# A change to a kernel

A Trainium2 kernel in raw Bass. Each change is traced through the code before it is run; then its result is given, and at the end why.

## The inputs

The reference program's inputs, by name, type and shape:

~~~text
x: float32 [8, 256, 144]
cond_1152: float32 [8, 144]
L0_cond_W_qkv: float32 [144, 432]
L0_cond_b_qkv: float32 [432]
L0_cond_W_proj: float32 [144, 144]
L0_cond_b_proj: float32 [144]
L0_cond_W_fc1: float32 [144, 576]
L0_cond_b_fc1: float32 [576]
L0_cond_W_fc2: float32 [576, 144]
L0_cond_b_fc2: float32 [144]
L0_cond_W_ada: float32 [144, 864]
L0_cond_b_ada: float32 [864]
L1_cond_P: float32 [144, 64]
L1_cond_W: float32 [2016, 144]
L1_cond_b: float32 [2016]
~~~

## The kernel

This version passes the check below. Parts that the changes do not touch are left out, as marked.

~~~python
from contextlib import ExitStack
import concourse.bass as bass
from concourse import mybir
F32 = mybir.dt.float32
BF16 = mybir.dt.bfloat16
ACT = mybir.ActivationFunctionType
ALU = mybir.AluOpType
AX = mybir.AxisListType
def cond_seq_program(nc, x, cond_t, w_qkv, w_rests, w_proj, w_fc1, w_fc2, w_ada, p_mat, p_t, w_rot, out):
    B, L, C = x.shape
    H = 16
    D = C // H
    FF = w_fc1.shape[1]
    R = p_mat.shape[1]
    NV = R * R
    VC = w_rot.shape[1]
    LT = L // 128
    NT = B * LT
    CB = C - 128
    QC = 96
    NQ = 2 * C // QC
    FC = FF // 128
    FL = FF - 128 * FC
    G = H // 4
    H2 = H // 2
    SR = 6 * CB + 3
    KS = 6 * D
    ATT_SCALE = float(D) ** -0.5
    ATT_EPS = 1e-6
# ... lines 30 to 38 stand in the diff
    PAIR_STEPS = 12
    ctx = ExitStack()
    with ctx:
        def sb(name, shape, dt=F32):
            return ctx.enter_context(nc.sbuf_tensor(name, shape, dt))
# ... lines 44 to 58 left out
        masks = wrest[:, 3 * C + FF:3 * C + FF + 2]
        whigh = sb("whigh", [SR, 3 * C + FF], BF16)
        wsum = sb("wsum", [SR, FF])
        wstack = sb("wstack", [SR, 3 * C + FF], BF16)
# ... lines 63 to 83 left out
        msr = sb("msr", [128, B, 4, CB])
# ... lines 85 to 115 left out
        xin = sb("xin", [128, NT, C])
# ... lines 117 to 129 left out
        hTa = sb("hTa", [128, 4, L])
        hTr = sb("hTr", [SR, 4, L], BF16)
# ... lines 132 to 139 stand in the diff
        nmT = sb("nmT", [2 * H2, 2, L], BF16)
        pex = sb("pex", [128, 4, 4, L])
        hTf = pex[0:CB + 1, 3, 0, :]
        oT = sb("oT", [128, 2, G // 2, L])
# ... lines 144 to 156 left out
        ps = [ps2[:, i, :] for i in range(2)]
# ... lines 158 to 165 left out
        def s(name):
            if name not in S:
                S[name] = sem(name)
            return S[name]
# ... lines 170 to 180 left out
        def await_fill(eng, name, b):
            bank, k = place[name, b]
            eng.wait_ge(s(f"bank{bank}_filled"), k + 1)
# ... lines 184 to 186 left out
        def await_drain(eng, name, b):
            bank, k = place[name, b]
            eng.wait_ge(s(f"bank{bank}_drained"), k + 1)
        def real(b):
            return 0 <= b < B
        A_FIRST, A_END = -2, B
        B_FIRST, B_LAST = -2, B + 1
        def chain_steps(t, n):
            at = PROLOGUE_STEPS + (t + 1) * NS + n
            return range(at, at + 1) if at < CHAIN else range(0)
# ... lines 197 to 203 stand in the diff
        for t, slots in ((EXPM, (7,)), (3, (3, 7)), (4, (3, 5, 7)), (5, (3, 5, 7)), (6, (3, 7)), (7, (3, 5, 7))):
# ... lines 205 to 216 stand in the diff
            mm = nc.tensor.matmul
# ... lines 218 to 238 left out
            def chain(steps):
                for i in steps:
                    if i < R - 1:
                        eliminate(i)
                    elif i < R - 1 + N_BASIS:
                        basis(i - (R - 1))
                    else:
                        reflect(i - (R - 1) - N_BASIS)
            def quarters(bank, a, b, cols, n, part):
                for i in range(4):
                    at = slice(cols + n * i, cols + n * i + n)
# ... lines 250 to 260 left out
            def modulation_columns(k):
                if k == 0:
                    pe.wait_ge(s("silu_ready"), 2)
                    pe.wait_ge(s("wada_first"), 32)
                silu_a, silu_b = siluT[:, 0, 0:B], siluT[0:CB + 1, 1, 0:B]
                for i in range(2):
                    at = C * (3 * k + i)
                    main = slice(4 * B * k + B * i, 4 * B * k + B * i + B)
                    last = project(st_bank[1][:, main], wada_a[:, at:at + 128], wada_b[:, at:at + 128], silu_a, silu_b)
                    if k == 0:
                        last = project(st_bank[1][0:CB, B * (2 + i):B * (3 + i)], wada_a[:, at + 128:at + C], wada_b[:, at + 128:at + C], silu_a, silu_b)
                last.then_inc(s("adaT_filled"), 1)
# ... lines 273 to 294 left out
            def times_square(bank):
                pe.wait_ge(s("qq_ready"), 2)
                m = claim(pe, bank, "e0", 0)
                for p in range(BP):
                    for e in range(2):
                        for half in (slice(0, R), slice(R, 2 * R)):
                            at = (2 * p + e) * R
                            last = mm(m[half, at:at + R], a2[half, p, :], qq[half, p, e, :], start=True, stop=True)
                filled(last, "e0", 0)
            def square(n, bank):
                pe.wait_ge(s("ef_ready"), n + 1)
                m = claim(pe, bank, "square", n)
                for p in range(BP):
                    for e in range(2):
                        for half in (slice(0, R), slice(R, 2 * R)):
                            at = (2 * p + e) * R
# ... lines 311 to 319 left out
            def transpose_h(n, bank):
                m = claim(pe, bank, "hT", n)
                pe.wait_ge(s("normed"), n + 1)
                for lt in range(LT):
                    last = tr(m[:, 128 * lt:128 * lt + 128], hb[:, n % 2, lt, 0:128], ident[:, :])
                if n < 1:
                    filled(last, "hT", n)
                    for lt in range(LT):
                        last = tr(ps[1][0:CB, 128 * lt:128 * lt + 128], hb[:, n % 2, lt, 128:C], ident[:, :])
                    last.then_inc(s("hTf_filled"), 1)
                    return
                if n == 1:
                    pe.wait_ge(s("identb_ready"), 1)
                pe.wait_ge(s("h_parts"), n)
                for lt in range(LT):
                    last = tr(m[0:SR, L + 64 * lt:L + 64 * lt + 64].bitcast(BF16), hr[:, n % 2, lt, :], identb[:, :])
                filled(last, "hT", n)
            def qk(name, chunks, b, bank, part=None):
                if part in (None, 0):
                    await_drain(pe, "hT", b)
                    claim(pe, bank, name, b)
                    if b < 1:
                        pe.wait_ge(s("hTf_ready"), 1)
                        pe.wait_ge(s("wqkv_loaded"), 32)
                m = shared[bank]
                for c in chunks:
                    cols = slice(QC * c, QC * c + QC)
                    if b < 1:
                        last = project(m[0:QC, (c % 2) * L:(c % 2) * L + L], wqkv_a[:, cols], wqkv_b[:, cols], hTa[:, 0, :], hTf)
                        continue
                    last = project(m[0:QC, (c % 2) * L:(c % 2) * L + L], wqkv_a[:, cols], wqkv_r[:, cols], hTa[:, b % 4, :], hTr[:, b % 4, :])
                if part in (None, 1):
                    filled(last, name, b)
            def values(b, bank):
                m = claim(pe, bank, "values", b)
                for lt in range(LT):
                    rows = slice(128 * lt, 128 * lt + 128)
                    if b < 1:
                        last = project(m[:, C * lt:C * lt + C], hTa[:, 0, rows], hTf[:, rows], wqkv_a[:, 2 * C:3 * C], wqkv_b[:, 2 * C:3 * C])
                        continue
                    last = project(m[:, C * lt:C * lt + C], hTa[:, b % 4, rows], hTr[:, b % 4, rows], wqkv_a[:, 2 * C:3 * C], wqkv_r[:, 2 * C:3 * C])
                filled(last, "values", b)
# ... lines 362 to 368 stand in the diff
                for i in range(2):
                    for e in range(2):
                        ins = mm(ps[e][:, L * i:L * i + L], qs[64 * e:64 * e + KS, b % 3, 2 * g + i, 128 * lt:128 * lt + 128],
                                 ks[64 * e:64 * e + KS, b % 3, 2 * g + i, :], start=True, stop=True)
                ins.then_inc(s("max_filled"), 1)
            def shift(b, hf, bank):
                pe.wait_ge(s("shift_ready"), 2 * b + hf + 1)
# ... lines 376 to 379 left out
            def scores(t, n):
                g, mt = divmod(n, LT)
                u = NS * t + n
                if n in (0, NS // 2):
                    pe.wait_ge(s("shift_loaded"), 64 * t + 32 * (n // (NS // 2) + 1))
# ... lines 385 to 391 left out
            def weighted(t, g, bank):
# ... lines 393 to 398 left out
                for mt in range(LT):
                    n = 2 * g + mt
                    pe.wait_ge(s("exp_done"), NS * t + n + 1)
# ... lines 402 to 410 left out
            def by_token(t, lt, bank):
                await_drain(pe, "oT1", t)
# ... lines 413 to 422 left out
            def channels(t, bank):
                await_drain(pe, "tt1", t)
                m = claim(pe, bank, "oc", t)
                filled(two_chunks(m, otok), "oc", t)
            def projection(t, bank):
                await_drain(pe, "oc", t)
                m = claim(pe, bank, "proj", t)
                for lt in range(LT):
                    rows = slice(128 * lt, 128 * lt + 128)
                    last = project(m[:, C * lt:C * lt + C], oTa[:, rows], oTb[:, rows], wp[:, 0, :], wp[:, 1, :])
                filled(last, "proj", t)
            def turn_a(t):
# ... lines 435 to 448 stand in the diff
                        if real(t):
                            shift(t, 1, 5)
                        if real(t - 1):
# ... lines 452 to 488 left out
            def without_reader(n):
# ... lines 490 to 529 stand in the diff
                turn_a(t)
            def up_projection(p, part):
                if part == 0:
                    for b in (2 * p, 2 * p + 1):
                        await_drain(pe, "hT", B + b)
                slots = slice(2 * (p % 2), 2 * (p % 2) + 2)
                chunks = range(2 * part, min(2 * part + 2, FC + 1))
                at = (FC + 1) * p + chunks[-1]
                if at >= 4:
                    pe.wait_ge(s("gelu_done"), at - 3)
# ... lines 540 to 562 left out
            def coordinates(b):
                await_drain(pe, "x2T", b)
# ... lines 565 to 570 left out
            def rotation(p, banks):
                m = [claim(pe, banks[lt], f"w{lt}", p) for lt in range(LT)]
                for i in range(2):
                    for lt in range(LT):
                        half = slice(R * lt, R * lt + R)
                        ins = mm(m[lt][:, C * i:C * i + C], zT[half, 2 * p + i, :], fq[half, 2 * p + i, :], start=True, stop=True)
# ... lines 577 to 583 stand in the diff
            up_projection(0, 0)
# ... lines 585 to 589 left out
            for u in range(PAIRS):
# ... lines 591 to 624 left out
                chain(mlp_steps(u, 10))
                coordinates(2 * u)
                chain(mlp_steps(u, 11))
            chain(mlp_steps(PAIRS, 0))
# ... lines 629 to 635 stand in the diff
            await_drain(pe, "z", B - 1)
# ... lines 637 to 639 left out
        def _(dve):
# ... lines 641 to 645 left out
            def eliminate(k):
# ... lines 647 to 649 left out
                nc.vector.scalar_tensor_tensor(out=gm[:, k + 1:k + R + 1], in0=m4[0:R, 1:R + 1], scalar=gp[:, 1:2], in1=gm[:, k + 1:k + R + 1],
                                               op0=ALU.mult, op1=ALU.add).then_inc(s("g_ready"), 1)
                dve.wait_ge(s("g_ready"), k + 2)
            def basis(i):
# ... lines 654 to 656 left out
                elif i == 1:
# ... lines 658 to 660 left out
                    nc.vector.tensor_reduce(qn[:, 0:1], qsq[:, :], AX.X, ALU.add).then_inc(s("qn_ready"), 1)
                elif i == N_BASIS - 2:
                    dve.wait_ge(s("qn_root"), 1)
                    nc.vector.tensor_scalar(qt[:, :], qtu[:, :], qn[:, 4:5], None, ALU.mult).then_inc(s("qt_ready"), 1)
                elif i == N_BASIS - 1:
# ... lines 666 to 669 left out
                    nc.vector.scalar_tensor_tensor(out=qst[:, :], in0=qa[0:R, :], scalar=0.5, in1=half_i[0:R, 0, :],
                                                   op0=ALU.mult, op1=ALU.add).then_inc(s("sign_ready"), 1)
                    dve.wait_ge(s("sign_ready"), 1)
            def reflect(k):
                row = m4[0:R, 0:R - k]
                dve.wait_ge(s("pivot_row"), k + 1)
                nc.vector.tensor_scalar(pm[:, k:k + 1], row[:, 0:1], 0.5, row[:, 0:1], ALU.is_lt, ALU.subtract).then_inc(s("pivot_kept"), 1)
# ... lines 677 to 681 left out
                nc.vector.scalar_tensor_tensor(out=qst[:, k + 1:R], in0=row[:, 1:R - k], scalar=piv[:, 1:2], in1=qst[:, k + 1:R],
                                               op0=ALU.mult, op1=ALU.add).then_inc(s("sign_ready"), 1)
                dve.wait_ge(s("sign_ready"), k + 2)
            def chain(steps):
                for i in steps:
                    if i < R - 1:
                        eliminate(i)
                    elif i < R - 1 + N_BASIS:
                        basis(i - (R - 1))
                    else:
                        reflect(i - (R - 1) - N_BASIS)
# ... lines 693 to 699 left out
            def stack_of_weights():
                cols = slice(0, 3 * C)
                dve.wait_ge(s("wrest_loaded"), 16)
                nc.vector.tensor_copy(whigh[:, cols], wrest[:, cols]).then_inc(s("wstack_ready"), 1)
                dve.wait_ge(s("wstack_ready"), 1)
                nc.vector.scalar_tensor_tensor(out=wrest[:, cols], in0=whigh[:, cols], scalar=masks[:, 0:1], in1=wrest[:, cols],
                                               op0=ALU.mult, op1=ALU.add).then_inc(s("wstack_ready"), 1)
                dve.wait_ge(s("wstack_ready"), 2)
                nc.vector.tensor_copy(whigh[:, cols], wrest[:, cols]).then_inc(s("wstack_ready"), 1)
                dve.wait_ge(s("wstack_ready"), 3)
                nc.vector.scalar_tensor_tensor(out=wstack[:, cols], in0=whigh[:, cols], scalar=masks[:, 1:2], in1=wrest[:, cols],
                                               op0=ALU.mult, op1=ALU.add).then_inc(s("wstack_ready"), 1)
# ... lines 712 to 716 left out
            def modulation_columns(k):
                dve.wait_ge(s("adaT_filled"), k + 1)
                dve.wait_ge(s("one_more_ready"), 2)
                nc.vector.tensor_tensor(adaT[:, 2 * k:2 * k + 2, :].rearrange("p i b -> p (i b)"), st_bank[1][:, 4 * B * k:4 * B * k + 2 * B],
                                        one_more[:, 0:2, :].rearrange("p i b -> p (i b)"), ALU.add).then_inc(s("adaT_ready"), 1)
                if k == 0:
                    nc.vector.tensor_tensor(adaTr[:, :, :].rearrange("p i b -> p (i b)"), st_bank[1][0:CB, 2 * B:4 * B],
                                            one_more[0:CB, 0:2, :].rearrange("p i b -> p (i b)"), ALU.add).then_inc(s("adaT_ready"), 1)
# ... lines 725 to 729 left out
            def rest_of(name, b, c0, n):
                m = await_fill(dve, name, b)
                dve.wait_ge(s("hi_ready"), 2 * b + (1 if name == "qk2" else 2))
                both = m[0:QC, 0:n * L].rearrange("p (c l) -> p c l", c=n)
                drained(nc.vector.tensor_tensor(qkr[:, c0:c0 + n, :], both, parts[:, 0, c0:c0 + n, :], ALU.subtract), name, b)
                await_drain(dve, name, b)
            def split(b):
                nc.vector.tensor_copy(parts[:, 1, :, :], qkr[:, :, :]).then_inc(s("mid_ready"), 1)
                dve.wait_ge(s("mid_ready"), b + 1)
                nc.vector.tensor_tensor(parts[:, 2, :, :], qkr[:, :, :], parts[:, 1, :, :], ALU.subtract).then_inc(s("low_ready"), 1)
            def batch_rows():
                dve.wait_ge(s("ada_filled"), 1)
                for k in range(2):
                    for i in range(2):
                        at = C * (3 * k + i) + 128
# ... lines 745 to 815 left out
            def shift(b, hf):
# ... lines 817 to 821 left out
                nc.vector.tensor_tensor(nmb[:, :, hf, :, 1, :], heads, nmb[:, :, hf, :, 0, :], ALU.subtract).then_inc(s("shift_ready"), 1)
# ... lines 823 to 831 left out
            def gated(name, b, which, to):
                m = await_fill(dve, name, b)
                if b:
                    dve.wait_ge(s("x1_ready" if which == 0 else "x2_ready"), b)
# ... lines 836 to 843 left out
            def turn_a(t):
                for n in range(NS):
# ... lines 846 to 866 left out
                    if (t, n) in SQUARES:
# ... lines 868 to 873 stand in the diff
            dve.wait_ge(s("gm_ready"), 2)
            dve.wait_ge(s("below_ready"), 2)
            silu_of_cond()
# ... lines 877 to 905 stand in the diff
            gated("proj", B - 2, 0, res[:, :, :])
# ... lines 907 to 909 left out
            for u in range(PAIRS):
                for i in range(PAIR_STEPS):
# ... lines 912 to 916 left out
                        mlp_statistics(B - 1)
# ... lines 918 to 924 stand in the diff
            for i in range(3):
                rotated_basis(i)
            for p in range(BP):
                for lt in range(LT):
                    m = await_fill(dve, f"w{lt}", p)
                    xb = xin[:, 2 * LT * p:2 * LT * p + 2 * LT, :].rearrange("p (b t) c -> p b t c", t=LT)[:, :, lt, :]
# ... lines 931 to 938 stand in the diff
            nc.scalar.activation(cexp[:, :], csb[:, :], ACT.Exp, scale=-1.0).then_inc(s("cexp_ready"), 1)
            act.dma_start(wrest[:, :], w_rests).then_inc(s("wrest_loaded"), 16)
            act.wait_ge(s("zero_ready"), 1)
            nc.scalar.copy(ve[:, :, :, :, :].rearrange("p s t h e -> p (s t h e)"), zero[:, :].to_broadcast([128, 3 * LT * H * 32])).then_inc(s("ve_zeroed"), 1)
            def ada_rows():
                act.wait_ge(s("ada_filled"), 1)
                for i in range(4):
                    n = 6 * C // 4
                    nc.scalar.copy(ada[:, n * i:n * i + n], st_bank[0][32 * i:32 * i + B, 0:n]).then_inc(s("ada_copied"), 1)
            def v_kept(i):
                m = await_fill(act, "v", i)
                drained(nc.scalar.copy(vsb[:, i, :], m[:, :]), "v", i)
            def high_part(name, b, c0, n):
                m = await_fill(act, name, b)
                both = m[0:QC, 0:n * L].rearrange("p (c l) -> p c l", c=n)
                nc.scalar.copy(parts[:, 0, c0:c0 + n, :], both).then_inc(s("hi_ready"), 1)
            def evac_hT(n):
                m = await_fill(act, "hT", n)
                b, which = n % B, n // B
                if which == 0:
                    act.wait_ge(s("adaT_ready"), 2)
                elif n == B:
                    act.wait_ge(s("adaT_ready"), 3)
                if n == 2:
                    act.wait_ge(s("padded"), 5)
                if 4 <= n < B + 4:
                    await_fill(act, "values", n - 4)
                elif n >= B + 4:
                    act.wait_ge(s("fc1_filled"), 3 * ((n - B - 4) // 2 + 1))
                ins = nc.scalar.activation(hTa[:, n % 4, :], m[:, 0:L], ACT.Identity, bias=adaT[:, 2 * which, b:b + 1], scale=adaT[:, 2 * which + 1, b:b + 1])
                if n < 1:
                    drained(ins, "hT", n)
                    return
                drained(nc.scalar.copy(hTr[:, n % 4, :], m[0:SR, L:L + L // 2].bitcast(BF16)), "hT", n)
            def evac_qk(name, b, c0, n):
                m = await_fill(act, name, b)
                if b > 1:
                    act.wait_ge(s("rest_ready"), b - 1)
                else:
                    await_drain(act, "qk2", 0)
                    await_drain(act, "qk01", 0)
                act.wait_ge(s("part0_written"), 16 * b)
# ... lines 981 to 989 stand in the diff
                    act.wait_ge(s("ve_zeroed"), 2)
                if b >= 3:
                    await_fill(act, "oT1", b - 3)
                ins = nc.scalar.copy(ve[:, b % 3, :, :, 0:D], m[:, 0:LT * C].rearrange("p (t h d) -> p t h d", t=LT, d=D))
                drained(ins, "values", b)
                await_drain(act, "values", b)
# ... lines 996 to 1006 left out
            def evac_oT(t, pair):
# ... lines 1008 to 1010 left out
                drained(nc.scalar.copy(oT[:, t % 2, pair, :], m[:, 0:L]), f"oT{pair}", t)
            def shift(b, hf):
                m = await_fill(act, f"nmT{hf}", b)
# ... lines 1014 to 1019 stand in the diff
                    await_fill(act, "proj", t - 1)
                nc.scalar.copy(oTa[:, :], m[:, 0:L])
                drained(nc.scalar.copy(oTb[0:CB + 1, :], m[0:CB + 1, L:2 * L]), "oc", t)
            def turn_a(t):
                for n in range(NS):
# ... lines 1025 to 1031 stand in the diff
                            shift(0, 0)
                    rows = NS * t + n + 5
                    if 0 <= rows < NV // VC:
                        act.dma_start(wrT_a[:, VC * rows:VC * rows + VC], w_rot[(C + 1) * rows:(C + 1) * rows + 128, :]).then_inc(s("wr_loaded"), 16)
# ... lines 1036 to 1053 left out
                    if n == 6 and real(t + 3):
                        evac_qk("qk01", t + 3, 0, 2)
                    if (t, n) in ENTRIES:
                        v_kept(ENTRIES[t, n])
# ... lines 1058 to 1072 stand in the diff
            def gelu(p, part):
                act.wait_ge(s("fc1_filled"), 3 * p + part + 1)
                if p >= 2 and part == 0:
# ... lines 1076 to 1085 left out
            def x2_transposed(b):
                m = await_fill(act, "x2T", b)
                nc.scalar.copy(x2Ta[:, :], m[:, 0:L])
                drained(nc.scalar.copy(x2Tb[0:CB, :], m[0:CB, L:2 * L]), "x2T", b)
            def z_kept(b):
                m = await_fill(act, "z", b)
                drained(nc.scalar.copy(zT[:, b, :], m[:, 0:128]), "z", b)
# ... lines 1093 to 1097 left out
            for u in range(PAIRS):
# ... lines 1099 to 1113 left out
                if 2 * u + 5 < B:
                    evac_hT(B + 2 * u + 5)
                z_kept(2 * u)
            x2_transposed(B - 1)
# ... lines 1118 to 1124 stand in the diff
            sp.dma_start(wada_a[:, first], w_ada[0:128, first]).then_inc(s("wada_first"), 16)
# ... lines 1126 to 1142 stand in the diff
                    await_drain(sp, "qk01", b)
                    await_drain(sp, "qk2", b)
                sp.dma_start(scr_qk[0].rearrange("(c p) n -> p c n", p=QC), parts[:, 0, :, :]).then_inc(s("part0_written"), 16)
                for i, name in ((1, "mid_ready"), (2, "low_ready")):
                    sp.wait_ge(s(name), b + 1)
                    sp.dma_start(scr_qk[i].rearrange("(c p) n -> p c n", p=QC), parts[:, i, :, :]).then_inc(s(f"part{i}_written"), 16)
            def stack(b):
# ... lines 1150 to 1166 stand in the diff
                for q in range(4):
                    sp.dma_start(scr_v.rearrange("b (h q i) j -> q b h (i j)", h=2, q=4)[q], vsb[32 * q:32 * q + B, :, :]).then_inc(s("v_written"), 16)
            def upper_rows():
                sp.wait_ge(s("v_written"), 64)
                for i in range(2):
                    rows = slice(R // 2 * i, R // 2 * i + R // 2)
                    sp.dma_start(up[rows, :, :], scr_v.rearrange("b i j -> i b j")[rows]).then_inc(s("up_loaded"), 16)
            parts_out(0)
            stack(0)
            for t in range(-1, B):
# ... lines 1177 to 1183 stand in the diff
                if t == 0:
                    sp.dma_start(wp[:, :, :], w_proj.rearrange("(a p) n -> p a n", p=128)).then_inc(s("wp_loaded"), 16)
                    sp.dma_start(wfc2[:, :, :], w_fc2.rearrange("p (c n) -> p c n", n=C)).then_inc(s("mlp_loaded"), 16)
# ... lines 1187 to 1193 stand in the diff
                if t == -1:
                    sp.wait_ge(s("ada_copied"), 4)
                    sp.dma_start(scr_ada, ada[:, :]).then_inc(s("ada_written"), 16)
                if real(t + 3):
                    parts_out(t + 3)
                if t == 0:
                    sp.wait_ge(s("ada_written"), 16)
                    for i, at in enumerate((2, 5)):
                        sp.dma_start(gates[:, i, :, :], scr_ada[:, at * C:at * C + C].partition_broadcast(128)).then_inc(s("gates_loaded"), 16)
            for p in range(BP):
# ... lines 1204 to 1210 stand in the diff
            steps = [0]
# ... lines 1212 to 1220 left out
            def weight_stack():
                cols = slice(3 * C, 3 * C + FF)
# ... lines 1223 to 1235 stand in the diff
                then(nc.gpsimd.tensor_tensor(t1, t0, of, ALU.mult))
                then(nc.gpsimd.tensor_scalar(t0, t1, -0.5, 1.5, ALU.mult, ALU.add))
                return nc.gpsimd.tensor_tensor(to, t0, root, ALU.mult)
            def deviations(tiles):
                then(nc.gpsimd.tensor_scalar(lnv[:, tiles], mv[:, tiles, 1], ATT_EPS, None, ALU.add))
                nc.gpsimd.tensor_scalar(negmu[:, tiles], mv[:, tiles, 0], -1.0, None, ALU.mult)
                then(inverse_root(lnv[:, tiles], lnr[:, tiles], lnt[:, tiles], lnu[:, tiles], rstd[:, tiles]))
            def normalise(n):
                b, which, slot = n % B, n // B, n % 2
                if n >= 2:
                    await_fill(pool, "hT", n - 2)
                for lt in range(LT):
                    i = LT * b + lt
# ... lines 1249 to 1256 stand in the diff
                    return hr[:, slot, :, CB * first:CB * (first + count)].rearrange("p t (i c) -> p t i c", c=CB)
                def repeated(v, count):
                    return v.unsqueeze(2).to_broadcast([128, LT, count, CB])
                then(nc.gpsimd.tensor_tensor(hm[:, :, 0, :], hb[:, slot, :, 128:C], tiled(1), ALU.mult))
# ... lines 1261 to 1264 left out
                nc.gpsimd.tensor_tensor(hr[:, slot, :, 5 * CB:6 * CB], hrest[:, :, :], hr[:, slot, :, 3 * CB:4 * CB], ALU.subtract).then_inc(s("h_parts"), 1)
            def split(b):
                await_drain(pool, "qk01", b)
                await_drain(pool, "qk2", b)
                if b == 1:
                    pool.wait_ge(s("low_ready"), 1)
                nc.gpsimd.tensor_tensor(qkr[:, :, :], qk32[:, :, :], parts[:, 0, :, :], ALU.subtract).then_inc(s("rest_ready"), 1)
                pool.wait_ge(s("rest_ready"), b)
                if b:
                    pool.wait_ge(s("part1_written"), 16 * b)
                nc.gpsimd.tensor_copy(parts[:, 1, :, :], qkr[:, :, :]).then_inc(s("mid_ready"), 1)
                pool.wait_ge(s("mid_ready"), b + 1)
                if b:
                    pool.wait_ge(s("part2_written"), 16 * b)
                nc.gpsimd.tensor_tensor(parts[:, 2, :, :], qkr[:, :, :], parts[:, 1, :, :], ALU.subtract).then_inc(s("low_ready"), 1)
            def shift(b, hf):
                pool.wait_ge(s("max_done"), NS * b + 4 * hf + 4)
                await_fill(pool, f"nmT{hf}", b - 1)
                heads = nm[:, :, :, 4 * hf:4 * hf + 4]
                then(nc.gpsimd.tensor_copy(nmb[:, :, hf, :, 0, :], heads))
                nc.gpsimd.tensor_tensor(nmb[:, :, hf, :, 1, :], heads, nmb[:, :, hf, :, 0, :], ALU.subtract).then_inc(s("shift_ready"), 1)
            def added(name, b, to, done):
                await_drain(pool, name, b)
                xb = xin[:, LT * b:LT * b + LT, :]
                nc.gpsimd.tensor_tensor(xb, xb, to, ALU.add).then_inc(s(done), 1)
# ... lines 1290 to 1312 left out
            pool.wait_ge(s("mv_ready"), 1)
# ... lines 1314 to 1317 left out
            nc.gpsimd.memset(hr[:, :, :, 6 * CB:SR], 1.0).then_inc(s("ones_ready"), 1)
# ... lines 1319 to 1334 stand in the diff
                nc.gpsimd.affine_select(out=half_i[:, :, :], in_=half_i[:, :, :], compare_op=ALU.not_equal, fill=0.5, base=-R * i,
# ... lines 1336 to 1339 left out
            for lt in range(LT):
# ... lines 1341 to 1351 stand in the diff
                    shift(t + 1, 0)
                if t == BASIS_TURN:
                    basis_norms()
                if real(t - 2):
                    mlp_deviations(t - 2)
                if real(t + 3):
                    split(t + 3)
            await_fill(pool, "oT1", B - 1)
            for lt in range(LT):
                half = slice(64 - 64 * lt, 128 - 64 * lt)
# ... lines 1362 to 1377 stand in the diff
    f = {k: np.asarray(v, np.float32) for k, v in inputs.items()}
    rows = lambda w, b: np.concatenate([f[w], f[b][None, :]], 0)
    w_qkv = rows('L0_cond_W_qkv', 'L0_cond_b_qkv')
    by_dimension = [k * C + (2 * h + e) * D + d for k in range(2) for d in range(D) for e in range(2) for h in range(H // 2)]
    w_qkv = w_qkv[:, by_dimension + list(range(2 * C, 3 * C))]
    w_fc1 = rows('L0_cond_W_fc1', 'L0_cond_b_fc1')
    both = np.concatenate([w_qkv, w_fc1], 1)[128:]
    part = np.array([i for i in (0, 1, 2, 0, 1, 0) for _ in range(16)] + [0, 1, 2])
    masks = -np.stack([part >= 1, part == 2], 1).astype(np.float32)
# ... lines 1387 to 1421 left out
~~~

## The check

Each version is built for the chip and then run in the instruction-level simulator with its race detector on. The run must end, and the outputs must be finite and agree with the reference within bounds. A version can fail by a data race, a semaphore race, a deadlock, NaN or inf, wrong values, a read of memory that it has not written, or a refusal by the build. The simulator fills memory that was never written with NaN and refuses most reads of bytes that still belong to an earlier tile.

## Change 1, to the kernel above

~~~diff
--- before.py
+++ after.py
@@ -30,9 +30,8 @@
     SQUARINGS = 14
     BP = B // 2
     NS = 2 * G
-    Q_ROWS = [(0, 1, 2), (3, 4), (5,)]
-    K_ROWS = [(0, 3, 5), (1, 4), (2,)]
-    PROLOGUE_STEPS = 10
+    ROWS = [(0, 0), (0, 1), (1, 1), (1, 0), (0, 2), (2, 0)]
+    PROLOGUE_STEPS = 9
     N_BASIS = 6
     CHAIN = (R - 1) + N_BASIS + R
     PAIRS = B // 2
@@ -132,8 +131,8 @@
         qk32 = sb("qk32", [QC, NQ, L])
         qkr = sb("qkr", [QC, NQ, L])
         parts = sb("parts", [QC, 3, NQ, L], BF16)
-        qs = sb("qs", [128, 3, H2, L], BF16)
-        ks = sb("ks", [128, 3, H2, L], BF16)
+        qks = sb("qks", [128, 2, 3, H2, L], BF16)
+        qs, ks = qks[:, 0, :, :, :], qks[:, 1, :, :, :]
         ve = sb("ve", [128, 3, LT, H, 32])
         nm = sb("nm", [128, LT, 2, H2])
         nmb = sb("nmb", [128, LT, 2, 2, 2, H2 // 2], BF16)
@@ -197,7 +196,7 @@
         def mlp_steps(t, i):
             at = PROLOGUE_STEPS + (B + 1) * NS + PAIR_STEPS * t + i
             return range(at, at + 1) if at < CHAIN else range(0)
-        BASIS_TURN = (R + 1 - PROLOGUE_STEPS) // NS - 1
+        BASIS_TURN = (R - PROLOGUE_STEPS) // NS - 1
         ENTRIES = {(1, 0): 0, (1, 3): 1}
         EXPM = 2
         SQUARES = {}
@@ -205,12 +204,31 @@
             for n in slots:
                 SQUARES[t, n] = len(SQUARES)
         assert len(SQUARES) == SQUARINGS
-        def stack_rows(eng, b, to, which, part, rows):
+        def stack_rows(eng, b, row, which=None):
             qkv = scr_qk.rearrange("t (k d e h) n -> t k e d (h n)", k=2, d=D, e=2)
-            for row in rows:
-                for e in range(2):
-                    at = 64 * e + D * row
-                    eng.dma_start(to[at:at + D, b % 3, :, :].rearrange("p h l -> p (h l)"), qkv[part, which, e]).then_inc(s("stacks_loaded"), 16)
+            for e in range(2):
+                at = 64 * e + D * row
+                if which is not None:
+                    eng.dma_start(qks[at:at + D, which, b % 3, :, :].rearrange("p h l -> p (h l)"), qkv[ROWS[row][which], which, e]).then_inc(s("stacks_loaded"), 16)
+                    continue
+                q, k = (qkv[ROWS[row][w], w, e] for w in range(2))
+                both = bass.AP(q.tensor, q.offset, [[2 * H2 * L, D], [k.offset - q.offset, 2], [1, H2 * L]])
+                eng.dma_start(qks[at:at + D, :, b % 3, :, :].rearrange("p w h l -> p w (h l)"), both).then_inc(s("stacks_loaded"), 16)
+        def stack_after(eng, b, part):
+            if part == 0:
+                stack_rows(eng, b, 0)
+                stack_rows(eng, b, 3, 1)
+                stack_rows(eng, b, 5, 1)
+            if part == 1:
+                stack_rows(eng, b, 1)
+                stack_rows(eng, b, 2)
+                stack_rows(eng, b, 3, 0)
+            if part == 2:
+                stack_rows(eng, b, 4)
+        def shift_rows(eng, b, hf):
+            for e in range(2):
+                at = 64 * e + KS
+                eng.dma_start(qks[at:at + 2, 0, b % 3, 4 * hf:4 * hf + 4, :].rearrange("t h l -> t (h l)"), nmT[H2 * e:H2 * e + H2, hf, :]).then_inc(s("shift_loaded"), 16)
         block = ctx.enter_context(nc.Block())
         @block.tensor
         def _(pe):
@@ -362,7 +380,7 @@
             def maxima(b, n):
                 g, lt = divmod(n, LT)
                 if n == 0:
-                    pe.wait_ge(s("stacks_loaded"), 384 * (b + 1))
+                    pe.wait_ge(s("stacks_loaded"), 256 * (b + 1))
                 u = NS * b + n
                 if u:
                     pe.wait_ge(s("max_done"), u)
@@ -435,14 +453,26 @@
                 for n in range(NS):
                     if real(t + 1):
                         maxima(t + 1, n)
+                    if t == 0 and n == 0:
+                        pe.wait_ge(s("ada_copied"), 4)
+                        pe.wait_ge(s("adaT_ready"), 3)
                     if real(t):
                         scores(t, n)
                     chain(chain_steps(t, n))
                     if t == -1:
+                        if n == 0:
+                            transpose_h(1, 6)
+                        if n == 1:
+                            pe.wait_ge(s("wstack_ready"), 4)
+                            qk("qk2", (2,), 1, 6)
                         if n == 2:
+                            qk("qk01", (0, 1), 1, 5)
+                        if n == 3:
                             values(1, 7)
                         if n == 4:
                             shift(0, 0, 5)
+                        if n == 7:
+                            modulation_columns(1)
                     if n == 0 and real(t - 1):
                         weighted(t - 1, G - 1, 7)
                     if n == 1:
@@ -490,40 +520,29 @@
                 for _ in range(n):
                     mm(m7[:, :], idle[:, 0:128], idle[:, :], start=True, stop=True)
             pe.wait_ge(s("idle_ready"), 1)
-            without_reader(6)
+            without_reader(8)
             pe.wait_ge(s("ident_ready"), 2)
             pe.wait_ge(s("p_loaded"), 32)
             pe.wait_ge(s("gm_ready"), 2)
             mm(m4[0:R, 0:R], pa[:, :], pa[:, :], start=True, stop=False)
             mm(m4[0:R, 0:R], pbm[:, :], pbm[:, :], start=False, stop=True).then_inc(s("gram_filled"), 1)
-            without_reader(2)
+            modulation_columns(0)
+            transpose_h(0, 6)
             chain(range(0, 1))
-            modulation_columns(0)
+            qk("qk2", (2,), 0, 7)
+            qk("qk01", (0,), 0, 5, 0)
             chain(range(1, 2))
-            transpose_h(0, 6)
+            qk("qk01", (1,), 0, 5, 1)
             conditioning(0)
             conditioning(1)
             chain(range(2, 3))
-            qk("qk2", (2,), 0, 7)
-            qk("qk01", (0,), 0, 5, 0)
             chain(range(3, 4))
-            qk("qk01", (1,), 0, 5, 1)
             modulation_rests()
             chain(range(4, 5))
-            modulation_columns(1)
-            chain(range(5, 6))
             values(0, 7)
-            chain(range(6, 7))
-            transpose_h(1, 6)
-            chain(range(7, 8))
-            pe.wait_ge(s("wstack_ready"), 4)
-            qk("qk2", (2,), 1, 6)
-            chain(range(8, 9))
-            qk("qk01", (0, 1), 1, 5)
-            chain(range(9, 10))
+            chain(range(5, 9))
             pe.wait_ge(s("ones_ready"), 4)
             pe.wait_ge(s("msr_ready"), 1)
-            pe.wait_ge(s("ada_copied"), 4)
             for t in range(-1, B):
                 if t == 1:
                     pe.wait_ge(s("wp_loaded"), 16)
@@ -577,7 +596,7 @@
                         if i == 1:
                             filled(ins, f"w{lt}", p)
             pe.wait_ge(s("mlp_loaded"), 32)
-            pe.wait_ge(s("wstack_ready"), 10)
+            pe.wait_ge(s("wfc_ready"), 6)
             weighted(B - 1, G - 1, 7)
             pe.wait_ge(s("exp_done"), NS * B)
             pe.wait_ge(s("max_done"), NS * B)
@@ -629,7 +648,8 @@
             x2_channels(B - 1)
             chain(mlp_steps(PAIRS, 1))
             coordinates(B - 1)
-            chain(mlp_steps(PAIRS, 2))
+            for i in range(2, 4):
+                chain(mlp_steps(PAIRS, i))
             for i in range(3):
                 rotate_basis(i, 5 + i)
             pe.wait_ge(s("fq_ready"), 3)
@@ -868,6 +888,7 @@
                         squared(SQUARES[t, n])
                     if n == 7 and t == -1:
                         shift(0, 1)
+                        modulation_columns(1)
             nc.vector.memset(idle[:, :], 0.0).then_inc(s("idle_ready"), 1)
             dve.wait_ge(s("x0_loaded"), 16)
             statistics(range(0, 2), "mv_ready")
@@ -877,29 +898,28 @@
             dve.wait_ge(s("gram_filled"), 1)
             nc.vector.tensor_copy(gm[:, 0:R], m4[0:R, 0:R]).then_inc(s("g_ready"), 1)
             dve.wait_ge(s("g_ready"), 1)
-            chain(range(0, 1))
             normalised()
             modulation_columns(0)
-            chain(range(1, 2))
+            chain(range(0, 1))
             last_channels()
             dve.wait_ge(s("x1_loaded"), 16)
             statistics(range(2, 4), "mv_ready")
+            rest_of("qk2", 0, 2, 1)
+            stack_of_weights()
+            chain(range(1, 2))
+            rest_of("qk01", 0, 0, 2)
+            split(0)
             batch_rows()
             chain(range(2, 3))
-            rest_of("qk2", 0, 2, 1)
-            chain(range(3, 4))
-            stack_of_weights()
-            rest_of("qk01", 0, 0, 2)
-            split(0)
-            chain(range(4, 5))
             dve.wait_ge(s("x2_loaded"), 16)
             statistics(range(4, 8), "mv_ready")
-            chain(range(5, 6))
-            modulation_columns(1)
+            chain(range(3, 4))
+            dve.wait_ge(s("msr_filled"), 1)
+            nc.vector.tensor_copy(msr[:, :, :, :].rearrange("p b i c -> p (b i c)"), ps[0][:, :]).then_inc(s("msr_ready"), 1)
             for k in range(2):
+                chain(range(4 + k, 5 + k))
                 statistics(range(8 + 4 * k, 12 + 4 * k), "mv_ready")
-                chain(range(6 + k, 7 + k))
-            chain(range(8, 10))
+            chain(range(6, 9))
             dve.wait_ge(s("pt_loaded"), 16)
             for t in range(-1, B):
                 turn_a(t)
@@ -918,7 +938,7 @@
                     if i == 10:
                         gated("fc2", 2 * u + 1, 1, res2[:, :, :])
                     chain(mlp_steps(u, i))
-            for i in range(3):
+            for i in range(4):
                 chain(mlp_steps(PAIRS, i))
             signs()
             signed_exponential()
@@ -931,8 +951,8 @@
                     drained(nc.vector.tensor_tensor(xb, m[:, 0:2 * C].rearrange("p (b c) -> p b c", b=2), xb, ALU.add), f"w{lt}", p)
         @block.scalar
         def _(act):
-            xv = x.rearrange("b (t p) c -> p (b t) c", p=128)
-            act.dma_start(xin[:, 0:2, :], xv[:, 0:2, :]).then_inc(s("x0_loaded"), 16)
+            xv = x.rearrange("b (p t) c -> p b t c", t=LT)
+            act.dma_start(xin[:, 0:LT, :], xv[:, 0, :, :]).then_inc(s("x0_loaded"), 16)
             act.dma_start(pa[:, :], p_mat[0:128, :]).then_inc(s("p_loaded"), 16)
             act.dma_start(pbm[:, :], p_mat[128:C, :]).then_inc(s("p_loaded"), 16)
             act.wait_ge(s("cond_loaded"), 16)
@@ -981,9 +1001,6 @@
                 both = m[0:QC, 0:n * L].rearrange("p (c l) -> p c l", c=n)
                 nc.scalar.copy(qk32[:, c0:c0 + n, :], both).then_inc(s("qk_kept"), 1)
                 drained(nc.scalar.copy(parts[:, 0, c0:c0 + n, :], both), name, b)
-            def first_k_stack(i):
-                act.wait_ge(s(f"part{i}_written"), 16)
-                stack_rows(act, 0, ks, 1, i, K_ROWS[i])
             def evac_values(b):
                 m = await_fill(act, "values", b)
                 if b == 0:
@@ -1014,6 +1031,11 @@
                 if b:
                     act.wait_ge(s("shift_loaded"), 64 * (b - 1) + 32 * hf + 32)
                 drained(nc.scalar.copy(nmT[:, hf, :], m[0:2 * H2, 0:L // 2].bitcast(BF16)), f"nmT{hf}", b)
+                if b == 0:
+                    await_drain(act, f"nmT{hf}", b)
+                    if hf == 0:
+                        act.wait_ge(s("ks_ones"), 32)
+                    shift_rows(act, b, hf)
             def channels(t):
                 m = await_fill(act, "oc", t)
                 if t:
@@ -1025,7 +1047,13 @@
                     if real(t):
                         exp(t, n)
                     if t == -1:
+                        if n == 0:
+                            evac_hT(1)
+                        if n == 1:
+                            evac_qk("qk2", 1, 2, 1)
                         if n == 2:
+                            evac_qk("qk01", 1, 0, 2)
+                        if n == 3:
                             evac_values(1)
                             act.dma_start(wrT_b.rearrange("p (c n) -> p c n", n=VC), w_rot.rearrange("(c p) n -> p c n", p=C + 1)[128:C + 1]).then_inc(s("wr_loaded"), 16)
                         if n == 4:
@@ -1058,15 +1086,11 @@
             evac_hT(0)
             high_part("qk2", 0, 2, 1)
             high_part("qk01", 0, 0, 2)
-            act.wait_ge(s("msr_filled"), 1)
-            nc.scalar.copy(msr[:, :, :, :].rearrange("p b i c -> p (b i c)"), ps[0][:, :]).then_inc(s("msr_ready"), 1)
-            first_k_stack(0)
+            act.wait_ge(s("part0_written"), 16)
+            stack_after(act, 0, 0)
+            act.wait_ge(s("part2_written"), 16)
+            stack_rows(act, 0, 5, 0)
             evac_values(0)
-            first_k_stack(1)
-            first_k_stack(2)
-            evac_hT(1)
-            evac_qk("qk2", 1, 2, 1)
-            evac_qk("qk01", 1, 0, 2)
             ada_rows()
             for t in range(-1, B):
                 turn_a(t)
@@ -1118,7 +1142,7 @@
             z_kept(B - 1)
         @block.sync
         def _(sp):
-            xv = x.rearrange("b (t p) c -> p (b t) c", p=128)
+            xv = x.rearrange("b (p t) c -> p b t c", t=LT)
             first = slice(0, 2 * C)
             others = slice(2 * C, 6 * C)
             sp.dma_start(csb[:, :], cond_t).then_inc(s("cond_loaded"), 16)
@@ -1126,17 +1150,17 @@
             sp.dma_start(wada_b[:, first], w_ada[128:C + 1, first]).then_inc(s("wada_first"), 16)
             sp.dma_start(wqkv_a[:, :], w_qkv[0:128, :]).then_inc(s("wqkv_loaded"), 16)
             sp.dma_start(wqkv_b[:, :], w_qkv[128:C + 1, :]).then_inc(s("wqkv_loaded"), 16)
+            sp.dma_start(xin[:, LT:2 * LT, :], xv[:, 1, :, :]).then_inc(s("x1_loaded"), 16)
             sp.dma_start(wada_a[:, others], w_ada[0:128, others]).then_inc(s("wada_loaded"), 16)
             sp.dma_start(wada_b[:, others], w_ada[128:C + 1, others]).then_inc(s("wada_loaded"), 16)
-            sp.dma_start(xin[:, 2:4, :], xv[:, 2:4, :]).then_inc(s("x1_loaded"), 16)
-            sp.dma_start(xin[:, 4:NT, :], xv[:, 4:NT, :]).then_inc(s("x2_loaded"), 16)
+            sp.dma_start(xin[:, 2 * LT:NT, :].rearrange("p (b t) c -> p b t c", t=LT), xv[:, 2:B, :, :]).then_inc(s("x2_loaded"), 16)
             sp.dma_start(pT[:, :], p_t).then_inc(s("pt_loaded"), 16)
             sp.wait_ge(s("ones_ready"), 4)
             for e in range(2):
                 sp.dma_start(ks[64 * e + KS:64 * e + KS + 2, :, :, :].rearrange("t a h l -> t (a h l)"), onesb[:, :]).then_inc(s("ks_ones"), 16)
             def parts_out(b):
                 if b:
-                    sp.wait_ge(s("stacks_loaded"), 384 * b)
+                    sp.wait_ge(s("stacks_loaded"), 256 * b)
                 if b < 1:
                     sp.wait_ge(s("hi_ready"), 2)
                 else:
@@ -1150,17 +1174,15 @@
                 if b >= 3:
                     sp.wait_ge(s("scores_filled"), NS * (b - 3) + NS)
                 for i in range(3):
+                    if b == 0 and i == 0:
+                        continue
                     sp.wait_ge(s(f"part{i}_written"), 16 * b + 16)
-                    stack_rows(sp, b, qs, 0, i, Q_ROWS[i])
-                    if b:
-                        stack_rows(sp, b, ks, 1, i, K_ROWS[i])
+                    stack_after(sp, b, i)
+                    if b and i == 2:
+                        stack_rows(sp, b, 5, 0)
             def shift(b, hf):
                 await_drain(sp, f"nmT{hf}", b)
-                if hf == 0 and b == 0:
-                    sp.wait_ge(s("ks_ones"), 32)
-                for e in range(2):
-                    at = 64 * e + KS
-                    sp.dma_start(qs[at:at + 2, b % 3, 4 * hf:4 * hf + 4, :].rearrange("t h l -> t (h l)"), nmT[H2 * e:H2 * e + H2, hf, :]).then_inc(s("shift_loaded"), 16)
+                shift_rows(sp, b, hf)
             def entries_out():
                 for i in range(2):
                     await_drain(sp, "v", i)
@@ -1177,7 +1199,7 @@
                 if t == -1:
                     parts_out(1)
                     stack(1)
-                if real(t):
+                if t > 0:
                     shift(t, 1)
                 if t >= 0 and real(t + 2):
                     stack(t + 2)
@@ -1187,7 +1209,7 @@
                     sp.dma_start(wfc1_a[:, :], w_fc1).then_inc(s("mlp_loaded"), 16)
                 if t == 1:
                     entries_out()
-                if real(t + 1):
+                if t >= 0 and real(t + 1):
                     shift(t + 1, 0)
                 if t == 1:
                     upper_rows()
@@ -1204,7 +1226,7 @@
                 await_drain(sp, "w0", p)
                 await_drain(sp, "w1", p)
                 for b in (2 * p, 2 * p + 1):
-                    sp.dma_start(out[b].rearrange("(t p) c -> p t c", p=128), xin[:, LT * b:LT * b + LT, :]).then_inc(s("out_written"), 16)
+                    sp.dma_start(out[b].rearrange("(p t) c -> p t c", t=LT), xin[:, LT * b:LT * b + LT, :]).then_inc(s("out_written"), 16)
             sp.wait_ge(s("out_written"), 16 * B)
         @block.gpsimd
         def _(pool):
@@ -1223,13 +1245,13 @@
                 w, high = wrest[:, cols], whigh[:, cols]
                 pool.wait_ge(s("wrest_loaded"), 16)
                 for i in range(2):
-                    nc.gpsimd.tensor_copy(high, w).then_inc(s("wstack_ready"), 1)
-                    pool.wait_ge(s("wstack_ready"), 3 * i + 5)
-                    nc.gpsimd.tensor_scalar(wsum[:, :], high, masks[:, i:i + 1], None, ALU.mult).then_inc(s("wstack_ready"), 1)
-                    pool.wait_ge(s("wstack_ready"), 3 * i + 6)
-                    nc.gpsimd.tensor_tensor(wstack[:, cols] if i else w, wsum[:, :], w, ALU.add).then_inc(s("wstack_ready"), 1)
+                    nc.gpsimd.tensor_copy(high, w).then_inc(s("wfc_ready"), 1)
+                    pool.wait_ge(s("wfc_ready"), 3 * i + 1)
+                    nc.gpsimd.tensor_scalar(wsum[:, :], high, masks[:, i:i + 1], None, ALU.mult).then_inc(s("wfc_ready"), 1)
+                    pool.wait_ge(s("wfc_ready"), 3 * i + 2)
+                    nc.gpsimd.tensor_tensor(wstack[:, cols] if i else w, wsum[:, :], w, ALU.add).then_inc(s("wfc_ready"), 1)
                     if i == 0:
-                        pool.wait_ge(s("wstack_ready"), 7)
+                        pool.wait_ge(s("wfc_ready"), 3)
             def inverse_root(of, root, t0, t1, to):
                 then(nc.gpsimd.tensor_tensor(root, of, neghalf[0:of.shape[0], 0:of.shape[1]], ALU.pow))
                 then(nc.gpsimd.tensor_tensor(t0, root, root, ALU.mult))
@@ -1249,8 +1271,8 @@
                     ins = nc.gpsimd.tensor_scalar(hb[:, slot, lt, :], xin[:, i, :], negmu[:, i:i + 1], rstd[:, i:i + 1], ALU.add, ALU.mult)
                 ins.then_inc(s("normed"), 1)
                 pool.wait_ge(s("normed"), n + 1)
-                if n == 1:
-                    pool.wait_ge(s("msr_ready"), 1)
+            def last_parts(n):
+                b, which, slot = n % B, n // B, n % 2
                 def tiled(i):
                     return msr[:, b, 2 * which + i, :].unsqueeze(1).to_broadcast([128, LT, CB])
                 def stacked(first, count):
@@ -1319,16 +1341,6 @@
             pool.wait_ge(s("ve_zeroed"), 1)
             nc.gpsimd.memset(ve[:, :, :, :, D:D + 1], 1.0).then_inc(s("ve_zeroed"), 1)
             nc.gpsimd.tensor_copy(identb[:, :], ident[:, :]).then_inc(s("identb_ready"), 1)
-            pool.wait_ge(s("mv_ready"), 2)
-            deviations(slice(2, 4))
-            normalise(1)
-            split(1)
-            pool.wait_ge(s("mv_ready"), 3)
-            deviations(slice(4, 8))
-            normalise(2)
-            pool.wait_ge(s("mv_ready"), 5)
-            deviations(slice(8, NT))
-            weight_stack()
             nc.gpsimd.memset(half_i[:, :, :], 0.0).then_inc(s("half_ready"), 1)
             for i in range(2):
                 pool.wait_ge(s("half_ready"), i + 1)
@@ -1341,11 +1353,25 @@
                 half = slice(64 - 64 * lt, 128 - 64 * lt)
                 nc.gpsimd.memset(gT[0][half, FC, :, 128 * lt:128 * lt + 128], 1.0).then_inc(s("padded"), 1)
                 pool.wait_ge(s("padded"), 4 + lt)
+            pool.wait_ge(s("mv_ready"), 2)
+            deviations(slice(2, 4))
+            normalise(1)
+            weight_stack()
+            pool.wait_ge(s("msr_ready"), 1)
+            last_parts(1)
+            pool.wait_ge(s("mv_ready"), 3)
+            deviations(slice(4, 8))
+            normalise(2)
+            last_parts(2)
+            split(1)
+            pool.wait_ge(s("mv_ready"), 5)
+            deviations(slice(8, NT))
             for t in range(-1, B):
                 if t > 0:
                     shift(t, 1)
                 if t >= 0:
                     normalise(t + 3)
+                    last_parts(t + 3)
                 if real(t - 2):
                     added("proj", t - 2, res[:, :, :], "x1_ready")
                 if t >= 0 and real(t + 1):
@@ -1362,16 +1388,20 @@
                 nc.gpsimd.memset(gT[1][half, FC, :, 128 * lt:128 * lt + 128], 1.0).then_inc(s("gT1_ones"), 1)
                 pool.wait_ge(s("gT1_ones"), lt + 1)
             normalise(B + 3)
+            last_parts(B + 3)
             added("proj", B - 2, res[:, :, :], "x1_ready")
             mlp_deviations(B - 2)
             normalise(B + 4)
+            last_parts(B + 4)
             added("proj", B - 1, res[:, :, :], "x1_ready")
             mlp_deviations(B - 1)
             normalise(B + 5)
+            last_parts(B + 5)
             for b in range(B):
                 added("fc2", b, res2[:, :, :], "x2_ready")
                 if b < 2:
                     normalise(B + 6 + b)
+                    last_parts(B + 6 + b)
 _OUTS = [((8, 256, 144), 'float32')]
 def _laid_out(inputs, np):
     C, H, D, R = 144, 16, 9, 64
~~~

### Trace

1. Hunks in order.
   - Constants: `ROWS` replaces Q_ROWS/K_ROWS; `PROLOGUE_STEPS` 10→9.
   - `qs`/`ks` become views of `qks`.
   - `BASIS_TURN` uses R instead of R+1.
   - `stack_rows`, `stack_after` and `shift_rows` are new; a hand-built AP loads q and k in one DMA. `stacks_loaded` goes from 384 to 256 per batch.
   - PE: batch 1's hT, qk and values move into turn -1, `modulation_columns(1)` moves to n=7, the `ada_copied` wait moves to scores(0,0), and a wait for `adaT_ready` 3 is new there.
   - The tail chain gains a step. `wfc_ready` splits off from `wstack_ready`.
   - DVE: the prologue is reordered and the `msr` copy moves here from ScalarE.
   - Act: issues the first stacks and batch 0's shift rows.
   - x and out use the "(p t)" layout.
   - SP: `stack(0)` skips i=0; shifts of batch 0 are left out.
   - Pool: `normalise` is split into `normalise` and `last_parts`, and its prologue is reordered.

2. Chain length. R=64, so CHAIN = 63+6+64 = 133. The prologue takes 9 steps and the turns 9·8=72, which gives 81. Pairs take 4·12=48, which gives 129. The tail must then be 4: PE runs steps 0, 1 and range(2,4), and DVE runs range(4). All 133 are covered on both engines. `BASIS_TURN` = 55//8-1 = 5. The norm reduction is step 64, and (64-9)=55 puts it at turn 5, n=7. The root is needed at step 67, turn 6, n=2. The pool meets the wait in turn 5, so the order holds.

3. Stack counts. Per batch, part 0 issues row 0 (2 DMAs), row 3's k (2) and row 5's k (2). Part 1 issues row 1 (2), row 2 (2) and row 3's q (2). Part 2 issues row 4 (2), and row 5's q (2) is issued separately. That is 16 DMAs, 16·16=256. For b=0, Act issues 6+2 and SP issues 6+2; the total is again 256. Each (row, side) pair is written once, so none of the six stacked rows of `qks` stays NaN on either side.

4. The AP. The d stride in scr_qk's (k d e h) n layout is 2·H2·L, as written. `k.offset - q.offset` is positive for rows 0, 1, 2 and 4, the only ones loaded jointly. The destination takes its partitions from dim 0 alone (9 partitions, two blocks in the free dim), which is the legal form.

5. Which DRAM parts does each load read, and what was waited for? `ROWS[1]` is (0,1): q of part 0 with k of part 1. `ROWS[4]` is (0,2): q of part 0 with k of part 2. Both are issued by SP for b=0, inside `stack(0)`.
   - SP's trip at i=0 is `if b == 0 and i == 0: continue`, and this stands before `sp.wait_ge(s(f"part{i}_written"), 16 * b + 16)`. SP therefore never waits on `part0_written` for batch 0.
   - At i=1 it waits `part1_written` ≥ 16 and issues row 1, which reads scr_qk[0].
   - The old code waited `part0_written` on SP at i=0 before every load.

6. Does another path order scr_qk[0]'s write before that read? The write is `sp.dma_start(scr_qk[0]..., parts[:, 0, :, :]).then_inc(s("part0_written"), 16)` in `parts_out(0)`. SP then waits `mid_ready` ≥ 1 and `low_ready` ≥ 1, both from DVE's `split(0)`. That follows `rest_of("qk01", 0, 0, 2)`, which waits for the bank fill and `hi_ready`; neither concerns the DMA. Act waits `part0_written` ≥ 16 before `stack_after(act, 0, 0)`, but SP waits on nothing Act signals after that point before `stack(0)`. No semaphore path exists in the printed lines.

7. Does queue order close it? The Trainium skill's DMA page says two DMAs through the same engine are not ordered and gives the completion semaphore as the ordering an author has. The same page says the semaphore write lands after earlier writes from that SDMA engine. Both part writes are 96-row copies, likely spread over 16 engines alike, so on silicon `part1_written` at 16 may well imply part 0 landed. A detector that follows declared semaphores need not credit that. The code gives each part its own semaphore, as if none implied another. The suspicion stands, with that reservation.

8. Other batches. For b≥1, i=0 reaches the wait, so rows 1 and 4 are ordered by `part0_written` ≥ 16b+16. `parts_out(1)` waits 256, so the overwrite comes after every batch 0 read.

9. `shift_loaded` now mixes Act's queue (batch 0) and SP's. Could batch 1's increments meet PE's wait for 64 at scores(0,4)? Pool's shift(1,0) needs `max_done` 8+4=12, that is maxima(1,3) in turn 0. The PE transpose for it in turns t≥0 is left out; in turn -1 the printed one is at n=4, after that iteration's scores. Placed likewise, it follows the wait for 64. Nothing printed shows a race.

10. Split stack semaphore. DVE raises `wstack_ready` to 4, and PE waits for 4 before batch 1's qk. Pool raises `wfc_ready` to 6 with waits 1, 2, 3, 4, 5, and PE waits 6 before `up_projection`. The column ranges are disjoint. The counts agree.

11. PSUM moves. `modulation_rests` fills ps[0]; DVE copies it and raises `msr_ready`, which PE awaits before maxima. `modulation_columns(1)` writes st_bank[1] at turn -1, n=7, and DVE reads it after its own shift there. PE awaits `adaT_ready` 3 and `ada_copied` 4 before scores(0,0). The three increments are 2+1.

12. Deadlock. In turn -1 PE issues hT(1), qk2(1), qk01(1), values(1) at n=0,1,2,3, and Act evacuates at the same n. Pool's `last_parts(1)` awaits `msr_ready`, given by DVE after chain step 3, before turn -1. `split(1)` comes after `normalise(2)` and `last_parts(2)`; the `hT` 0 fill that `normalise(2)` awaits is early. maxima(0,0) needs 256, all issued before Act's turn -1. No cycle appears.

13. Layout. x is read and out is written with the same "(p t)" map, so tokens are only permuted consistently; statistics still use tile LT·b+lt. Values should agree.

14. Weighing. Counts, chain and banks close. The one open place is SP's batch 0 load of rows 1 and 4, reading scr_qk[0] with no wait on the DMA that writes it. It would be met in the prologue, at SP's `stack(0)`. The forecast is a data race on DRAM; the doubt is whether same-queue DMA order is credited.

Verdict before the run: it fails with a data race (chance of passing: 36 in 100).

### Result

The version passed the check. It also gave the right result on a Trainium2 chip.

## Why change 1 passed

A near version failed with a semaphore race:

~~~text
SemaphoreRace: Pool (I-4979) increments semaphore 130:wstack_ready from 2 to 3 and is not ordered after DVE (I-2494)'s wait for it >= 1, which can be met by DVE (I-2492) (incremented it to 1) and also by this update: on hardware the wait may pass after either.
~~~

From that version to this one:

~~~diff
--- before.py
+++ after.py
@@ -197,5 +197,5 @@
             at = PROLOGUE_STEPS + (B + 1) * NS + PAIR_STEPS * t + i
             return range(at, at + 1) if at < CHAIN else range(0)
-        BASIS_TURN = (R + 1 - PROLOGUE_STEPS) // NS - 1
+        BASIS_TURN = (R - PROLOGUE_STEPS) // NS - 1
         ENTRIES = {(1, 0): 0, (1, 3): 1}
         EXPM = 2
@@ -597,5 +597,5 @@
                             filled(ins, f"w{lt}", p)
             pe.wait_ge(s("mlp_loaded"), 32)
-            pe.wait_ge(s("wstack_ready"), 10)
+            pe.wait_ge(s("wfc_ready"), 6)
             weighted(B - 1, G - 1, 7)
             pe.wait_ge(s("exp_done"), NS * B)
@@ -1246,11 +1246,11 @@
                 pool.wait_ge(s("wrest_loaded"), 16)
                 for i in range(2):
-                    nc.gpsimd.tensor_copy(high, w).then_inc(s("wstack_ready"), 1)
-                    pool.wait_ge(s("wstack_ready"), 3 * i + 5)
-                    nc.gpsimd.tensor_scalar(wsum[:, :], high, masks[:, i:i + 1], None, ALU.mult).then_inc(s("wstack_ready"), 1)
-                    pool.wait_ge(s("wstack_ready"), 3 * i + 6)
-                    nc.gpsimd.tensor_tensor(wstack[:, cols] if i else w, wsum[:, :], w, ALU.add).then_inc(s("wstack_ready"), 1)
+                    nc.gpsimd.tensor_copy(high, w).then_inc(s("wfc_ready"), 1)
+                    pool.wait_ge(s("wfc_ready"), 3 * i + 1)
+                    nc.gpsimd.tensor_scalar(wsum[:, :], high, masks[:, i:i + 1], None, ALU.mult).then_inc(s("wfc_ready"), 1)
+                    pool.wait_ge(s("wfc_ready"), 3 * i + 2)
+                    nc.gpsimd.tensor_tensor(wstack[:, cols] if i else w, wsum[:, :], w, ALU.add).then_inc(s("wfc_ready"), 1)
                     if i == 0:
-                        pool.wait_ge(s("wstack_ready"), 7)
+                        pool.wait_ge(s("wfc_ready"), 3)
             def inverse_root(of, root, t0, t1, to):
                 then(nc.gpsimd.tensor_tensor(root, of, neghalf[0:of.shape[0], 0:of.shape[1]], ALU.pow))
~~~

The place most easily broken is the stack of weights, built on two engines. DVE's `stack_of_weights` counts itself with `dve.wait_ge(s("wstack_ready"), 1)`, 2 and 3. Pool's `weight_stack` now runs before `split(1)`.

In the earlier passing kernel Pool also incremented `wstack_ready`, but after `split(1)`. That awaits the drains of batch 1's qk, which PE starts only after `pe.wait_ge(s("wstack_ready"), 4)`. Pool's first increment was thus ordered after all four of DVE's, and its own wait of 5 counted from there.

With `weight_stack` moved up, no printed line orders its first increment after DVE's waits, or after the increments that those waits count. The near version kept one semaphore, and the message names exactly this: Pool raises `wstack_ready` from 2 to 3 unordered with DVE's wait for 1. The deciding rule comes from the message: a wait must not be one that can be met by an increment ordered neither after the wait nor after the increments that the wait counts.

This version gives Pool its own `wfc_ready`, with waits 1, 2, 3, 4 and 5, and PE waits for 6 before `up_projection`. `wstack_ready` then has only DVE's four increments, which is what PE's wait for 4 means. The column ranges, below and from `3 * C`, are disjoint.

The trace in hindsight. Steps 6, 7 and 14 went wrong; the facts of step 5 are right. They took SP's missing wait on `part0_written` as an open DRAM race and assumed that order through `part1_written` might not be credited. Step 7 reached the closing rule for the chip, then set it aside for the detector. The Trainium skill's DMA page says a semaphore increment lands only after every earlier write from that SDMA engine, across its queues. Both part copies span 96 rows, so k is 16, and SP issues part 0 first. All 16 increments of `part1_written` therefore imply that part 0 has landed. That the simulator credits it for this reason is likely, since no message names the pair; the chip also gave the right result.

Step 10 checked counts but never asked why the semaphore was split: Pool's `weight_stack()` had moved ahead of `split(1)`, the ordering it relied on.

Step 12 is loose: the 256 needs SP's eight loads too, not only Act's. Step 1 is loose as well: `values(1, 7)` was already in turn -1 and only moves from n=2 to n=3, and `stack_rows` is rewritten, not new.

To carry over. When a block is moved ahead of a wait that ordered its semaphore increments, check whether another engine's waits on that semaphore can now be met by them. Before calling a missing DMA wait a race, check whether a later DMA of the same queue that covers all the same SDMA engines is awaited in full.
